# A change to a kernel

A Trainium2 kernel in raw Bass. Each change is traced through the code before it is run; then its result is given, and at the end why.

## The inputs

The reference program's inputs, by name, type and shape:

~~~text
x: float32 [16, 256, 256]
ctx_1024: float32 [16, 256, 256]
mask_Bx1x1xS2_fk0: float32 [16, 1, 1, 256]
L0_attn_Wq: float32 [256, 256]
L0_attn_bq: float32 [256]
L0_attn_Wk: float32 [256, 256]
L0_attn_bk: float32 [256]
L0_attn_Wv: float32 [256, 256]
L0_attn_bv: float32 [256]
L0_attn_Wo: float32 [256, 256]
L0_attn_bo: float32 [256]
L0_xattn_ln_g: float32 [256]
L0_xattn_ln_b: float32 [256]
L0_xattn_w_in: float32 [1024, 256]
L0_xattn_wp_w1: float32 [128, 256]
L0_xattn_wp_b1: float32 [128]
L0_xattn_wp_ln_g: float32 [128]
L0_xattn_wp_ln_b: float32 [128]
L0_xattn_wp_w2: float32 [3, 128]
L0_xattn_wp_b2: float32 [3]
L0_xattn_w_out: float32 [256, 1024]
L0_xattn_b_out: float32 [256]
L0_ffn_gate_w: float32 [8, 256]
L0_ffn_expert_bias: float32 [8]
L0_ffn_w_up: float32 [8, 1024, 256]
L0_ffn_w_down: float32 [8, 256, 1024]
L1_attn_Wq: float32 [256, 1024]
L1_attn_bq: float32 [1024]
L1_attn_Wk: float32 [256, 1024]
L1_attn_bk: float32 [1024]
L1_attn_Wv: float32 [256, 1024]
L1_attn_bv: float32 [1024]
L1_attn_Wo: float32 [1024, 256]
L1_attn_bo: float32 [256]
L1_xattn_Wq: float32 [256, 256]
L1_xattn_Wk: float32 [256, 256]
L1_xattn_Wv: float32 [256, 256]
L1_xattn_Wo: float32 [256, 256]
L1_ffn_gate_w: float32 [64, 256]
L1_ffn_gate_b: float32 [64]
L1_ffn_expert_w: float32 [64, 256, 256]
L1_ffn_expert_b: float32 [64, 256]
~~~

## The kernel

This version passes the check below. Parts that the changes do not touch are left out, as marked.

~~~python
from contextlib import ExitStack
import concourse.bass as bass
from concourse import mybir
F32 = mybir.dt.float32
F32R = mybir.dt.float32r
I32 = mybir.dt.int32
U32 = mybir.dt.uint32
ALU = mybir.AluOpType
ACT = mybir.ActivationFunctionType
AXIS = mybir.AxisListType
P = 128
BATCH = 16
SEQ = 256
DIM = 256
TPB = SEQ // P
KC = DIM // P
# ... lines 17 to 21 left out
    def __init__(self, engine, semaphore, base=0):
        self.engine, self.semaphore, self.base, self.count = engine, semaphore, base, 0
# ... lines 24 to 45 left out
def staged(engine, turn):
    turn(-2, 0, True, False, False)
    turn(-1, 1, True, True, False)
    for b in range(2):
        turn(b, b, True, True, True)
    with engine.Fori(1, BATCH // 2 - 1) as pair:
        for p in range(2):
            turn(2 * pair + p, p, True, True, True)
    turn(BATCH - 2, 0, False, True, True)
    turn(BATCH - 1, 1, False, False, True)
class Shared:
    def __init__(self, nc, ctx):
        sb = lambda name, shape, dt=F32: ctx.enter_context(nc.sbuf_tensor(name, shape, dt))
# ... lines 59 to 61 left out
        self.ident = sb("ident", [P, P])
# ... lines 63 to 82 left out
    sb = lambda name, shape, dt=F32: ctx.enter_context(nc.sbuf_tensor(f"{phase}_{name}", shape, dt))
    ps = lambda name, shape, dt=F32: ctx.enter_context(nc.psum_tensor(f"{phase}_{name}", shape, dt))
    def sem(name):
        USED.append(ctx.enter_context(nc.semaphore(f"{phase}_{name}")))
        return USED[-1]
# ... lines 88 to 95 left out
        sb = lambda ctx, name, shape: ctx.enter_context(nc.sbuf_tensor(f"early_{name}", shape, F32))
        sem = lambda ctx, name: ctx.enter_context(nc.semaphore(f"early_{name}"))
# ... lines 98 to 120 left out
        sb, ps, sem = alloc(nc, ctx, "load")
# ... lines 122 to 188 left out
def norm_scales(nc, sh, name, twice=False):
    with ExitStack() as ctx:
        sb, ps, sem = alloc(nc, ctx, name)
# ... lines 192 to 218 left out
def l0_attention(nc, sh, early, x0, scratch, zeros, s_cleared):
    with ExitStack() as ctx:
        sb, ps, sem = alloc(nc, ctx, "a0")
# ... lines 222 to 329 left out
        with nc.Block() as block:
# ... lines 331 to 398 left out
            def _(act):
# ... lines 400 to 419 left out
                def take_p(b, p):
                    act.wait_ge(s_pTp, b + 1)
                    act.copy(pT[:, p].rearrange("p j s -> p (j s)"), pT_ps[:].rearrange("p j s -> p (j s)")).then_inc(s_pT, 1)
# ... lines 423 to 435 left out
            def _(dve):
                def normalise(b, p):
                    wait_past(dve, s_xTp, b - 1)
                    for t in range(TPB):
                        last = dve.tensor_scalar(xn[:, p, t, :], sh.x[:, TPB * b + t, :], sh.stats[:, TPB * b + t, 0:1],
                                                 sh.rstd[:, bass.ds(TPB * b + t, 1)], ALU.subtract, ALU.mult)
                        last.then_inc(s_xn, 1) if t == TPB - 1 else None
# ... lines 443 to 501 left out
        bank = [ps(f"bank{n}", [P, 512]) for n in range(8)]
# ... lines 503 to 509 left out
        sb, ps, sem = alloc(nc, ctx, "x0w")
# ... lines 511 to 562 left out
def l0_cross_mixing(nc, sh, bank, early, w1, b1, g1, be1, w2, b2):
# ... lines 564 to 566 left out
    with ExitStack() as ctx:
        sb, ps, sem = alloc(nc, ctx, "x0m")
# ... lines 569 to 603 left out
        s_load, s_col = sem("loaded"), sem("w2_loaded")
        s_n, s_acc, s_ps, s_act, s_dve, s_one = (sem("normalised"), sem("batch_summed"), sem("in_psum"), sem("act_step"),
                                                 sem("dve_step"), sem("ones_ready"))
        with nc.Block() as block:
# ... lines 608 to 626 left out
            def _(pe):
# ... lines 628 to 651 left out
                for h in range(XH):
                    o = bank[h // 4][:, h % 4 * P:(h % 4 + 1) * P]
                    cols = slice(h * P, (h + 1) * P)
# ... lines 655 to 674 left out
                pe.transpose(bank[6][:, 0:XH], h1[:], sh.ident[0:XH, 0:XH]).then_inc(s_ps, 1)
# ... lines 676 to 683 left out
            def _(act):
                act.copy(wg[0][:], wgT[:]).then_inc(s_high, 1)
# ... lines 686 to 701 left out
            def _(dve):
# ... lines 703 to 782 left out
                dve.tensor_scalar(diag[:, 1, :], sh.ident[0:XH, 0:XH], wts[:, 1:2], None, ALU.mult).then_inc(s_dve, 1)
# ... lines 784 to 787 left out
def l0_cross_batches(nc, sh, bank, early):
# ... lines 789 to 794 left out
    COUNT = {"X": 1, "Y": 1, "F": 8, "A": 3, "T": 1, "B": 4, "G": 4, "R": 1, "O": 1}
# ... lines 796 to 803 left out
    with ExitStack() as ctx:
        sb, ps, sem = alloc(nc, ctx, "x0b")
# ... lines 806 to 831 left out
        filled = {k: sem(f"{k}_filled") for k in COUNT}
        drained = {k: sem(f"{k}_drained") for k in COUNT}
# ... lines 834 to 839 left out
        with nc.Block() as block:
# ... lines 841 to 872 left out
            def _(pe):
                def job(kind, n, b, p, prior):
# ... lines 875 to 934 left out
                    last.then_inc(filled[kind], 1)
# ... lines 936 to 956 left out
            def _(act):
                def tokens(b):
                    if isinstance(b, int) and b >= BATCH:
                        return
                    for kind, dst in (("X", xT), ("Y", cT)):
                        act.wait_ge(filled[kind], b + 1)
                        act.copy(dst[0][:].rearrange("p k s -> p (k s)"), bank[place[(kind, 0)]][:]).then_inc(high[kind], 1)
# ... lines 964 to 971 left out
                def turned(b, n):
                    act.wait_ge(filled["G"], 4 * b + n + 1)
                    act.copy(gT[0][:, 2 * n:2 * n + 2, :].rearrange("p h s -> p (h s)"), bank[place[("G", n)]][:]).then_inc(
                        high["G"], 1)
                def back(b, p, after):
                    for n in range(3):
                        act.wait_ge(filled["A"], 3 * b + n + 1)
# ... lines 979 to 988 left out
                    act.wait_ge(filled["T"], b + 1)
                    act.activation(t_sb[:], bank[place[("T", 0)]][:, 0:DIM], ACT.Copy, scale=ww[:]).then_inc(drained["T"], 1)
                    act.wait_ge(filled["R"], b + 1)
                    act.copy(rT[:], bank[place[("R", 0)]][:, 0:SEQ]).then_inc(drained["R"], 1)
                    for n in range(4):
                        act.wait_ge(filled["B"], 4 * b + n + 1)
                        act.copy(b_sb[0][:, 2 * n:2 * n + 2, :].rearrange("p h d -> p (h d)"), bank[place[("B", n)]][:]).then_inc(
# ... lines 996 to 1015 left out
            def _(dve):
                def normalise(b):
                    for t in range(TPB):
                        tile = TPB * b + t
                        dve.tensor_scalar(xn[:, t, :], sh.x[:, tile, :], sh.stats[:, tile, 0:1], sh.rstd[:, bass.ds(tile, 1)],
                                          ALU.subtract, ALU.mult)
                        ins = dve.tensor_scalar(cn[:, t, :], context[:, tile, :], c_stats[:, tile, 0:1],
                                                c_rstd[:, bass.ds(tile, 1)], ALU.subtract, ALU.mult)
                    ins.then_inc(s_norm, 1)
# ... lines 1025 to 1029 left out
                def front(b, p):
                    for n in range(2 * SIDES):
                        side, half = n // 2, n % 2
                        dve.wait_ge(filled["F"], 8 * b + n + 1)
                        dve.tensor_tensor(f[:, p, side, half * 512:(half + 1) * 512], bank[place[("F", n)]][:],
                                          fbias[:, half * 512:(half + 1) * 512], ALU.add).then_inc(drained["F"], 1)
                        if n == 1 and not (isinstance(b, int) and b == BATCH - 1):
                            dve.wait_ge(filled["X"], b + 1)
                            dve.wait_ge(filled["Y"], b + 1)
# ... lines 1039 to 1042 left out
                def scale(b, p, step):
# ... lines 1044 to 1058 left out
                    wait_past(dve, filled["A"], 3 * b)
# ... lines 1060 to 1078 left out
                def back(b, p):
                    o = bank[place[("O", 0)]]
                    dve.wait_ge(filled["O"], b + 1)
# ... lines 1082 to 1122 left out
class AttentionWeights:
    def __init__(self, nc, sh, ctx, Wq, bq, Wk, bk, Wv, bv, Wo, bo):
        self.ones = sh.ones
        self.nc, self.sources, self.biases, self.out_row = nc, (Wq, Wk, Wv, Wo), (bk, bq, bv), bo
        sb, ps, sem = alloc(nc, ctx, "a1w")
# ... lines 1128 to 1133 left out
        self.s_w, self.s_b, self.s_col = [sem(f"weight{n}_loaded") for n in range(4)], sem("bias_row_loaded"), sem("bias_columns_loaded")
        self.s_prep, self.s_bias, self.s_wlow, self.s_whigh = sem("prepared"), sem("bias_in_psum"), sem("weight_low"), sem("weight_high")
    def allocate(self, ctx):
        sb, ps, sem = alloc(self.nc, ctx, "a1p")
        nat = [sb(f"w{n}_nat", [P, KC, A1_INNER]) for n in range(3)] + [sb("wo_nat", [P, A1_PAIRS, DIM])]
# ... lines 1139 to 1142 left out
    def load(self, sp):
# ... lines 1144 to 1150 left out
        w, by, parts = self.splits[n]
# ... lines 1152 to 1154 left out
        w, by, parts = self.splits[n]
# ... lines 1156 to 1175 left out
def l1_attention(nc, sh, prepared):
    DH = A1_DIM
    PAIRS = A1_PAIRS
# ... lines 1179 to 1182 left out
    with ExitStack() as ctx:
        sb, ps, sem = alloc(nc, ctx, "a1")
# ... lines 1185 to 1209 left out
        filled = {k: sem(f"{k}_filled") for k in per_batch}
        high = {k: sem(f"{k}_high") for k in "XC"}
        drained = {k: sem(f"{k}_drained") for k in per_batch}
# ... lines 1213 to 1240 left out
        with nc.Block() as block:
            @block.tensor
            def _(pe):
# ... lines 1244 to 1271 left out
                def piece(i, kind, number, own, b):
# ... lines 1273 to 1296 left out
                    last.then_inc(filled[kind], 1)
# ... lines 1298 to 1312 left out
            def _(act):
# ... lines 1314 to 1322 left out
                def drain(i, kind, number, own):
# ... lines 1324 to 1326 left out
                    act.wait_ge(filled[kind], done(kind, number, own))
                    if kind == "X":
                        act.copy(xT[0][:, number, :], bank[:, 0:SEQ]).then_inc(high["X"], 1)
# ... lines 1330 to 1334 left out
                    elif kind == "V":
                        half, t = number // TPB, number % TPB
                        act.copy(v[:, t, half * HALF_V:(half + 1) * HALF_V], bank[:]).then_inc(drained["V"], 1)
                def take_out(b, h):
                    act.wait_ge(s_op, PAIRS * b + h + 1)
                    if h == 0:
                        wait_past(act, filled["W"], TPB * b)
                    act.copy(outT[0][:, h, :], o_ps[h % 2][:, 0:SEQ]).then_inc(s_ohigh, 1)
# ... lines 1343 to 1357 left out
            def _(pool):
                def normalise(b, h):
                    g = PAIRS * b + h
                    pool.wait_ge(s_rden, g + 1)
                    p = prob[:, h % RING].rearrange("p n t s -> p (n t) s")
                    scale_of = rden[:, h % RING].rearrange("p n t -> p (n t)").unsqueeze(2).broadcast_to([P, 2 * TPB, SEQ])
                    last = pool.tensor_tensor(p, p, scale_of, ALU.mult)
                    last.then_inc(s_prob, 1)
# ... lines 1366 to 1376 left out
            def _(dve):
                def normalise(b):
                    for t in range(TPB):
                        ins = dve.tensor_scalar(xn[:, t, :], sh.x[:, TPB * b + t, :], sh.stats[:, TPB * b + t, 0:1],
                                                sh.rstd[:, bass.ds(TPB * b + t, 1)], ALU.subtract, ALU.mult)
                    ins.then_inc(s_xn, 1)
# ... lines 1383 to 1398 left out
                def drain(i, kind, number, own):
# ... lines 1400 to 1410 left out
                    elif kind == "W":
                        t = number
                        dve.wait_ge(filled["W"], done(kind, number, own))
# ... lines 1414 to 1422 left out
                def batch(b):
                    for h in range(PAIRS):
# ... lines 1425 to 1441 left out
                        if h == 2 and live(b) and live(b + 1):
                            dve.wait_ge(filled["X"], per_batch["X"] * (b + 1))
# ... lines 1444 to 1447 left out
PAIRS = HEADS // 2
# ... lines 1449 to 1466 left out
        sb, ps, sem = alloc(nc, outer, "x1")
# ... lines 1468 to 1476 left out
def l1_cross_project(nc, sh, head_rows, ctx_in, mask, Wq, Wk, Wv, Wo, wo, v, sel, mask_col, qk, top_rows, s_fixed):
    with ExitStack() as ctx:
        sb, ps, sem = alloc(nc, ctx, "x1p")
        both = lambda name, shape: [sb(f"{name}_{part}", shape, F32R) for part in ("high", "low")]
        wq, wk, wv = both("wq", [P, KC, DIM]), both("wk", [P, KC, DIM]), both("wv", [P, KC, DIM])
        nat = sb("w_nat", [P, 4, KC, DIM])
# ... lines 1483 to 1492 left out
        s_w, s_mask, s_high, s_low = [sem(f"weight{n}_loaded") for n in range(4)], sem("mask_loaded"), sem("weight_high"), sem("weight_low")
        s_neg, s_split, s_colp, s_col, s_mark, s_rows = (sem("mask_scaled"), sem("mask_split"), sem("mask_columns_in_psum"),
# ... lines 1495 to 1499 left out
        s_tok = [sem(f"context{p}_loaded") for p in range(2)]
# ... lines 1501 to 1516 left out
        with nc.Block() as block:
            @block.sync
            def _(sp):
                for n, w in enumerate((Wq, Wk, Wv, Wo)):
                    sp.dma_start(nat[:, n], rows(w)).then_inc(s_w[n], 16)
# ... lines 1522 to 1525 left out
                sp.dma_start(head_rows.mask[0], mask_high[:].bitcast(F32)).then_inc(s_rows, 16)
                sp.dma_start(head_rows.mask[1], mask_low[:].bitcast(F32)).then_inc(s_rows, 16)
                def batch(b, p, ahead):
                    if not (isinstance(b, int) and b + 2 >= BATCH):
                        sp.wait_ge(s_cp, b + 1)
                        sp.dma_start(tok[:, p], tokens[:, bass.ds(TPB * b + 2 * TPB, TPB), :]).then_inc(s_tok[p], 16)
# ... lines 1532 to 1537 left out
                sp.wait_ge(s_rows, 32)
# ... lines 1539 to 1610 left out
            def _(act):
# ... lines 1612 to 1614 left out
                def high(dst, src, filled, b, done):
                    act.wait_ge(filled, b + 1)
                    act.copy(dst, src).then_inc(done, 1)
# ... lines 1618 to 1643 left out
            def _(dve):
                def normalise(b, p):
                    wait_past(dve, s_xp, b - 1)
                    for t in range(TPB):
                        ins = dve.tensor_scalar(xn[:, p, t, :], sh.x[:, TPB * b + t, :], sh.stats[:, TPB * b + t, 0:1],
                                                sh.rstd[:, bass.ds(TPB * b + t, 1)], ALU.subtract, ALU.mult)
                    ins.then_inc(s_xn, 1)
# ... lines 1651 to 1683 left out
def l1_cross_attend(nc, sh, head_rows, wo, v, sel, mask_col, qk, top_rows):
# ... lines 1685 to 1687 left out
    with ExitStack() as ctx:
        sb, ps, sem = alloc(nc, ctx, "x1a")
# ... lines 1690 to 1703 left out
        s_ld = [[sem(f"rows{p}{half}_loaded") for half in range(2)] for p in range(2)]
# ... lines 1705 to 1707 left out
        filled = {k: sem(f"{k}_filled") for k in kinds}
        drained = {k: sem(f"{k}_drained") for k in kinds}
# ... lines 1710 to 1730 left out
        with nc.Block() as block:
            @block.sync
            def _(sp):
                by_pair = head_rows.planes.rearrange("m b (i n e) s -> m n e (b i) s", n=2, e=XROWS)
                def load(b, p, half):
                    i0 = slice(half * HALF, (half + 1) * HALF)
                    for n in range(2):
                        for side in range(2):
                            for r, name in enumerate(ROWS_OF[side]):
                                at = 64 * n + XROWS * r
                                sp.dma_start(qk[p][at:at + XROWS, side, i0, :].bitcast(F32),
                                             by_pair[PLANE[name], n][:, bass.ds(PAIRS * b + half * HALF, HALF), :]).then_inc(s_ld[p][half], 16)
                        at = 64 * n + 3 * XROWS
                        sp.dma_start(qk[p][at:at + 2, 1, i0, :].bitcast(F32),
                                     head_rows.mask[:, bass.ds(b, 1), :].broadcast_to([2, HALF, SEQ])).then_inc(s_ld[p][half], 16)
# ... lines 1746 to 1756 left out
            def _(pe):
# ... lines 1758 to 1782 left out
                def piece(i, kind, number, own, p, b):
# ... lines 1784 to 1804 left out
                    elif kind == "O":
                        pe.wait_ge(drained["B"], QUADS * (own + 1))
                        for k in range(KC):
                            for t in range(TPB):
                                last = pe.transpose(bank[:, k * SEQ + t * P:k * SEQ + (t + 1) * P], out[:, p, t, k * P:(k + 1) * P],
                                                    sh.ident[:])
# ... lines 1811 to 1816 left out
                    last.then_inc(filled[kind], 1)
# ... lines 1818 to 1830 left out
                with pe.Fori(2, BATCH // 2) as pair:
# ... lines 1832 to 1836 left out
            def _(act):
                def exponents(b, p, h):
# ... lines 1839 to 1842 left out
                    if h % 2 == 0 and not (isinstance(b, int) and b == 0 and c < 2):
                        act.wait_ge(filled["P"], QUADS * b + c - 1)
# ... lines 1845 to 1848 left out
                def drain(i, kind, number, own):
                    bank = fill[i % 2]
                    if kind == "M":
                        act.wait_ge(filled["M"], done("M", number, own))
                        wait_past(act, s_st, PAIRS * own + HALF * (number - 1))
                        act.copy(mT[:, number, :], bank[:, 0:SEQ]).then_inc(drained["M"], 1)
                    elif kind == "P":
                        act.wait_ge(filled["P"], done("P", number, own))
                        wait_past(act, filled["B"], QUADS * own + number - 1)
                        act.copy(oT[:, number % 2, :], bank[:, 0:SEQ]).then_inc(drained["P"], 1)
                    elif kind == "O":
                        act.wait_ge(filled["O"], own + 1)
                        wait_past(act, s_olow, own)
                        act.copy(exact[:], bank[:])
                        wait_past(act, filled["W"], own)
                        act.copy(outT[0][:].rearrange("p k s -> p (k s)"), bank[:]).then_inc(drained["O"], 1)
# ... lines 1865 to 1875 left out
            def _(pool):
                def batch(b, p):
                    if live(b):
                        if not (isinstance(b, int) and b < 2):
                            pool.wait_ge(filled["P"], QUADS * (b - 1))
                        pool.tensor_copy(mask_now[:, p, :].unsqueeze(2), mask_col[:, :, bass.ds(b, 1)])
                        pool.tensor_copy(v_now[:, p].rearrange("p t r -> p (t r)"),
                                         v[:, bass.ds(b, 1)].rearrange("p a t r -> p (a t r)")).then_inc(s_vnow, 1)
# ... lines 1884 to 1889 left out
            def _(dve):
# ... lines 1891 to 1895 left out
                def split_top(b, half):
                    done_halves = 2 * b + half
                    dve.wait_ge(s_max, PAIRS * b + HALF * (half + 1))
                    wait_past(dve, filled["M"], done_halves - 1)
# ... lines 1900 to 1904 left out
                def drain(i, kind, number, own, p):
                    bank = fill[i % 2]
                    if kind == "B":
                        n = done("B", number, own)
                        dve.wait_ge(filled["B"], n)
                        wait_past(dve, filled["O"], own - 1)
# ... lines 1911 to 1917 left out
                    elif kind == "W":
                        dve.wait_ge(filled["W"], own + 1)
                        xb = sh.x[:, bass.ds(TPB * own, TPB), :].rearrange("p t d -> p (t d)")
# ... lines 1921 to 1935 left out
def doubling_sum(dve, step, src, spare, axis_slice, count):
    a, b = src, spare
    shift = 1
    while shift < count:
        dve.tensor_copy(axis_slice(b, 0, shift), axis_slice(a, 0, shift))
        step.then(dve.tensor_tensor(axis_slice(b, shift, count), axis_slice(a, shift, count),
                                    axis_slice(a, 0, count - shift), ALU.add))
# ... lines 1943 to 1949 stand in the diff
        gw = sb("gw", [E, DIM])
        gwT = sb("gwT", [P, KC, E])
        gb = sb("gb", [P, E])
        xn = sb("xn", [P, 2, TPB, DIM])
        xT = sb("xT", [P, 2, KC, SEQ])
        logits = sb("logits", [P, TILES, E])
        best = sb("best", [P, TILES, 8])
        best_at = sb("best_at", [P, TILES, 8], U32)
        expert = sb("expert", [P, TILES, 8])
        pick = [chosen if chosen is not None else sb("pick0", [P, TILES, E])] + [sb(f"pick{j}", [P, TILES, E]) for j in range(1, K)]
        both = sb("both", [P, TILES, E]) if K > 1 else pick[0]
        iota_e = sb("iota_e", [P, E])
        before = sb("before", [P, P])
# ... lines 1963 to 1969 left out
        iota_t = sb("iota_t", [tiles, 1])
        past = sb("past", [tiles, E])
        table_f = sb("table_f", [tiles, 1])
# ... lines 1973 to 1978 left out
        PAIRS = BATCH // 2
# ... lines 1980 to 1982 left out
        if beside:
            beside.allocate(ps, sem)
# ... lines 1985 to 1988 left out
        with nc.Block() as block:
            @block.sync
            def _(sp):
                sp.dma_start(gw[:], gate_w).then_inc(s_w, 16)
                sp.dma_start(gb[:], broadcast_row(gate_b)).then_inc(s_w, 16)
                if beside:
                    beside.load(sp)
                if load:
                    load(sp)
            @block.gpsimd
            def _(pool):
                exact = dict(allow_small_or_imprecise_dtypes=True)
                pool.iota(iota_e[:], [[1, E]], base=0, channel_multiplier=0, **exact).then_inc(s_const, 1)
                pool.iota(steps32[:], [[granule, TILES]], base=0, channel_multiplier=0, **exact).then_inc(s_const, 1)
# ... lines 2003 to 2008 left out
            def _(pe):
                pe.wait_ge(s_w, 32)
                for k in range(KC):
                    last = pe.transpose(c_ps[0][:, k * E:(k + 1) * E], gw[:, k * P:(k + 1) * P], sh.ident[0:E, 0:E])
                last.then_inc(s_cp, 1)
                def turn(b, p):
                    pe.wait_ge(s_n, b + 1)
                    wait_past(pe, s_t, b - 1)
                    for k in range(KC):
                        for t in range(TPB):
                            last = pe.transpose(t_ps[p][:, k * SEQ + t * P:k * SEQ + (t + 1) * P], xn[:, p, t, k * P:(k + 1) * P],
                                                sh.ident[:])
# ... lines 2021 to 2030 left out
                def pair(n):
                    turn(2 * n, 0)
                    turn(2 * n + 1, 1)
                    beside.turn(pe, n)
                    gate(2 * n, 0)
                    gate(2 * n + 1, 1)
                def step(b, p, a, m, z):
                    if m:
# ... lines 2039 to 2045 stand in the diff
                for n in range(NB):
                    last = pe.matmul(c_ps[n][:, 0:NW], sh.ones[:], flat[:, n * NW:(n + 1) * NW], start=True, stop=True)
                last.then_inc(s_cp, 1)
                pe.wait_ge(s_dve, 2)
                for n in range(NB):
                    last = pe.matmul(c_ps[n][:, 0:NW], before[:], flat[:, n * NW:(n + 1) * NW], start=True, stop=True)
                last.then_inc(s_cp, 1)
                pe.wait_ge(s_dve, 3)
                pe.transpose(t_ps[0][0:1, 0:tiles], table_f[:], sh.ident[0:tiles, 0:tiles]).then_inc(s_cp, 1)
            @block.scalar
            def _(act):
                def turned(b, p):
                    act.wait_ge(s_tp, b + 1)
                    act.copy(xT[:, p].rearrange("p k s -> p (k s)"), t_ps[p][:]).then_inc(s_t, 1)
                def pair(n):
# ... lines 2061 to 2070 stand in the diff
                    act.activation(weights[:].rearrange("p k t -> p (k t)"), weights[:].rearrange("p k t -> p (k t)"),
                                   ACT.Exp).then_inc(s_act, 1)
            @block.vector
            def _(dve):
                dve.wait_ge(s_cp, 1)
                dve.tensor_copy(gwT[:].rearrange("p k e -> p (k e)"), c_ps[0][:, 0:KC * E]).then_inc(s_dve, 1)
                def normalise(b, p):
                    wait_past(dve, s_tp, b - 1)
                    for t in range(TPB):
                        tile = TPB * b + t
                        last = dve.tensor_scalar(xn[:, p, t, :], sh.x[:, tile, :], sh.stats[:, tile, 0:1],
                                                 sh.rstd[:, bass.ds(tile, 1)], ALU.subtract, ALU.mult)
                    last.then_inc(s_n, 1)
                def take(b, p):
                    dve.wait_ge(s_lp, b + 1)
# ... lines 2086 to 2096 stand in the diff
                    if z:
                        take(b, p)
# ... lines 2099 to 2105 stand in the diff
                own = sem("own_step")
                step = Steps(dve, own)
                for t in range(TILES):
                    last = dve.max(best[:, t, :], logits[:, t, :])
                step.then(last)
                for t in range(TILES):
                    last = dve.max_index(best_at[:, t, :], best[:, t, :], logits[:, t, :])
# ... lines 2113 to 2123 left out
                if K > 1:
                    dve.tensor_tensor(expo[:], logits[:], best[:, :, 0].unsqueeze(2).broadcast_to([P, TILES, E]), ALU.subtract)
                    dve.tensor_tensor(weights[:], best[:, :, 0:K].rearrange("p t k -> p k t"),
# ... lines 2127 to 2141 left out
                step.then(dve.tensor_scalar(past[:], ends[0:tiles, :], iota_t[:, 0:1], None, ALU.is_le))
# ... lines 2143 to 2145 left out
                step.then(dve.tensor_scalar(need[:], need[:], float(granule), None, ALU.mult))
# ... lines 2147 to 2157 left out
                step.then(dve.tensor_copy(slots[:], slot_f[:]))
                dve.wait_ge(s_cp, 4)
                step.then(dve.tensor_copy(table[:], t_ps[0][0:1, 0:tiles]))
                if K > 1:
                    dve.wait_ge(s_act, 2)
                    step.then(dve.tensor_reduce(esum[:], expo[:], AXIS.X, ALU.add))
                    step.then(dve.tensor_reduce(wsum[:], weights[:].rearrange("p k t -> p t k"), AXIS.X, ALU.add))
# ... lines 2165 to 2221 stand in the diff
            dve.tensor_copy(downT[:, e, 2 * n:2 * n + 2, :].rearrange("p c d -> p (c d)"),
                            self.bank[n % self.banks][:]).then_inc(self.drained, 1)
def dispatch_programs(nc, sh, sem, top_k, slots, xs, scratch_tokens, sent_before):
    s_n, s_sent = sem("dispatch_normalised"), sh.sent
    def vector(dve, between=None):
        for t in range(TILES):
            n = t % BUFFERS
            if t >= BUFFERS:
                dve.wait_ge(s_sent[n], sent_before + 16 * top_k * (t // BUFFERS))
# ... lines 2231 to 2234 left out
    def pool(gp):
        for t in range(TILES):
            gp.wait_ge(s_n, t + 1)
            for j in range(top_k):
                gp.indirect_dma_start(scratch_tokens, bass.IndirectOffsetOnAxis(ap=slots[:, j, t:t + 1], axis=0),
                                      xs[:, t % BUFFERS, :], None).then_inc(s_sent[t % BUFFERS], 16)
        for n in range(BUFFERS):
            gp.wait_ge(s_sent[n], sent_before + 16 * top_k * TILES // BUFFERS)
    return vector, pool
class ExpertRows:
    def __init__(self, nc, experts, up, down):
        self.up = nc.dram_tensor("up_rows", [experts * P, up], F32, kind="Internal").ap()
        self.down = nc.dram_tensor("down_rows", [experts * P, down], F32, kind="Internal").ap()
def l0_experts(nc, sh, outer, scratch, rows_of, gate_w, expert_bias, w_up, w_down):
    E, K, I = 8, 2, 1024
    IC = I // P
    GROUP = 2 * P
    NP = (2 * BATCH * SEQ + E * (GROUP - 1)) // GROUP
    sb, ps, sem = alloc(nc, outer, "e0")
    slots = sb("slots", [P, K, TILES], U32)
    weights = sb("weights", [P, K, TILES])
    table = sb("table", [1, NP], I32)
    with ExitStack() as ctx:
# ... lines 2258 to 2275 stand in the diff
                block.gpsimd(pool)
                block.sync(down.load)
                @block.tensor
                def _(pe):
                    for e in range(E):
# ... lines 2281 to 2288 stand in the diff
                                      downT[:, e].rearrange("p c d -> p (c d)")).then_inc(s_rows, 16)
                    act.wait_ge(s_rows, 16 * 2 * E)
                @block.vector
                def _(dve):
                    vector(dve, lambda t: down.take(dve, t // per, downT) if t % per == per - 1 else None)
    l0_experts_tiles(nc, sh, scratch, rows_of, table, E, NP)
    return slots, weights, NP * GROUP
def l0_experts_tiles(nc, sh, scratch, rows_of, table, E, NP):
    I = 1024
    IC = I // P
    W = KC * I
    TOK = 2 * P
    BANKS = 4
    with ExitStack() as ctx:
        sb, ps, sem = alloc(nc, ctx, "e0x")
# ... lines 2304 to 2306 left out
        up_raw = sb("up_raw", [P, 2, KC, I])
        down_raw = sb("down_raw", [P, 2, IC, DIM])
        up_w = both("up_w", [P, 2, KC, I])
        down_w = both("down_w", [P, 2, IC, DIM])
        h = sb("h", [P, BANKS, 2 * TOK])
        hT = both("hT", [P, 2, IC, TOK])
# ... lines 2313 to 2327 left out
        def over_groups(engine, step):
            for i in range(-2, 2):
                step(i, i % 2)
            with engine.Fori(1, (NP - UNROLLED) // 2) as pair:
# ... lines 2332 to 2336 left out
        def there(i):
            return not isinstance(i, int) or 0 <= i < NP
        def loads(i, p):
            return 16 * (i // 2 + 1) if isinstance(i, int) else 8 * (i - p) + 16
        with nc.Block() as block:
            @block.sync
            def _(sp):
                def fetch_x(i, p):
                    sp.dma_start(xg[:, p], tokens[:, bass.ds(2 * i, 2), :]).then_inc(s_x[p], 16)
                def expert(i):
                    return sp.value_load(table[0:1, bass.ds(i, 1)], min_val=0, max_val=E - 1)
                def fetch_up(i, p, after=0):
                    e = expert(i)
                    if not isinstance(after, int) or after:
                        sp.wait_ge(s_ul, after)
                    sp.dma_start(up_raw[:, p].rearrange("p k i -> p (k i)"), rows_of.up[bass.ds(e * P, P), :]).then_inc(s_u[p], 16)
                def fetch_down(i, p, after=0):
                    e = expert(i)
                    if not isinstance(after, int) or after:
                        sp.wait_ge(s_dl, after)
                    sp.dma_start(down_raw[:, p].rearrange("p c d -> p (c d)"),
                                 rows_of.down[bass.ds(e * P, P), :]).then_inc(s_d[p], 16)
# ... lines 2359 to 2363 left out
                def step(i, p):
# ... lines 2365 to 2370 left out
                    if there(i):
                        sp.wait_ge(s_y, i + 1)
                        sp.dma_start(results[:, bass.ds(2 * i, 2), :], y[:, p]).then_inc(s_st[p], 16)
# ... lines 2374 to 2377 left out
            def _(pe):
                def turn(i, p):
                    pe.wait_ge(s_x[p], loads(i, p))
                    wait_past(pe, s_t, i)
                    for k in range(KC):
                        for t in range(2):
                            last = pe.transpose(t_ps[:, k * TOK + t * P:k * TOK + (t + 1) * P], xg[:, p, t, k * P:(k + 1) * P],
                                                sh.ident[:])
                    last.then_inc(s_tp, 1)
                def up(i, p):
# ... lines 2388 to 2396 left out
                def down(i, p):
# ... lines 2398 to 2400 left out
                    for t in range(2):
                        last = split_product(pe, y_ps[p][:, t * DIM:(t + 1) * DIM],
                                             [([a[:, p, c, t * P:(t + 1) * P] for a in hT], [w[:, p, c, :] for w in down_w])
                                              for c in range(IC)])
                    last.then_inc(s_yp, 1)
                def step(i, p):
                    if there(i + 2):
                        turn(i + 2, p)
                    if there(i + 1):
                        up(i + 1, 1 - p)
# ... lines 2411 to 2414 left out
            def _(act):
                def front(i, p):
                    act.wait_ge(s_tp, i + 1)
                    act.copy(xT[0][:, p].rearrange("p k s -> p (k s)"), t_ps[:]).then_inc(s_xh, 1)
                    act.wait_ge(s_u[p], loads(i, p))
                    for k in range(KC):
                        act.copy(up_w[0][:, p, k, :], up_raw[:, p, k, :]).then_inc(s_uh, 1)
                def down_high(i, p):
                    act.wait_ge(s_d[p], loads(i, p))
                    wait_past(act, s_yp, i - 1)
                    for k in range(KC):
                        half = slice(k * IC // 2, (k + 1) * IC // 2)
                        act.copy(down_w[0][:, p, half, :], down_raw[:, p, half, :]).then_inc(s_dh, 1)
                def gelu(i, p):
                    for n in range(BANKS):
# ... lines 2430 to 2433 left out
                        act.copy(hT[0][:, p, 2 * n:2 * n + 2, :].rearrange("p c s -> p (c s)"), h[:, n, :]).then_inc(s_hh, 1)
# ... lines 2435 to 2479 left out
def l0_experts_combine(nc, sh, scratch, slots, weights, rows_used, following):
    K = 2
# ... lines 2482 to 2484 left out
    with ExitStack() as ctx:
        sb, ps, sem = alloc(nc, ctx, "e0c")
# ... lines 2487 to 2499 left out
        with nc.Block() as block:
# ... lines 2501 to 2503 left out
            def _(pool):
                for t in range(TILES):
# ... lines 2506 to 2508 left out
                    for j in range(K):
                        pool.indirect_dma_start(ya[:, n, j, :], None, scratch.results[0:rows_used, :],
                                                bass.IndirectOffsetOnAxis(ap=slots[:, j, t:t + 1], axis=0)).then_inc(s_got[n], 16)
            @block.scalar
            def _(act):
                def first(g):
                    if g >= OUTS:
                        act.wait_ge(s_done, g - OUTS + 1)
                    for t in range(g * G, (g + 1) * G):
                        n = t % GATHERS
                        act.wait_ge(s_got[n], 16 * K * (t // GATHERS + 1))
                        act.activation(out[:, g % OUTS, t % G, :], ya[:, n, 0, :], ACT.Copy,
                                       scale=weights[:, 0, t:t + 1]).then_inc(s_first, 1)
# ... lines 2522 to 2582 left out
def l1_experts(nc, sh, scratch, gate_w, gate_b, expert_w, expert_b, result, sent, gathered):
    E, K = 64, 1
    NT = MAX_TILES
    D = 8
    with ExitStack() as outer:
        sb, ps, sem = alloc(nc, outer, "e1")
        slots = sb("slots", [P, K, TILES], U32)
        table = sb("table", [1, NT], I32)
        chosen = sb("chosen", [P, TILES, E])
        eb = sb("eb", [E, DIM])
        s_ew = sem("experts_loaded")
        with ExitStack() as ctx:
# ... lines 2595 to 2605 left out
            vector, pool = dispatch_programs(nc, sh, sem, K, slots, xs, scratch.tokens, sent)
# ... lines 2607 to 2629 left out
            with nc.Block() as block:
                @block.sync
                def _(sp):
                    for n in range(D):
                        sp.dma_start(xg[:, n, :], scratch.tokens[n * P:(n + 1) * P, :]).then_inc(s_ld[n], 16)
                    def tile(i, n, turn):
                        if not (isinstance(i, int) and i >= NT - D):
                            sp.wait_ge(s_tp, i + 1)
                            sp.dma_start(xg[:, n, :], scratch.tokens[bass.ds((i + D) * P, P), :]).then_inc(s_ld[n], 16)
# ... lines 2639 to 2662 left out
                def _(act):
                    def turned(i, n):
                        act.wait_ge(s_tp, i + 1)
                        act.copy(xgT[:, n % 2].rearrange("p k s -> p (k s)"), t_ps[n % 2][:, 0:KC * P]).then_inc(s_t, 1)
                    def tile(i, n, turn):
# ... lines 2668 to 2670 left out
                        act.dma_start(scratch.results[bass.ds(i * P, P), :], y[:, n, :]).then_inc(s_st[n], 16)
# ... lines 2672 to 2682 left out
        with ExitStack() as ctx:
# ... lines 2684 to 2692 left out
            GROUP = 4
            with nc.Block() as block:
                @block.gpsimd
                def _(pool):
                    for t in range(TILES):
# ... lines 2698 to 2700 left out
                        pool.indirect_dma_start(y[:, n, :], None, scratch.results,
                                                bass.IndirectOffsetOnAxis(ap=slots[:, 0, t:t + 1], axis=0)).then_inc(s_got[n], 16)
                @block.tensor
                def _(pe):
                    for t in range(TILES):
                        if t >= 2:
                            pe.wait_ge(s_c, t - 1)
                        pe.transpose(c_ps[t % 2][0:E, 0:P], chosen[:, t, :], sh.ident[:]).then_inc(s_cp, 1)
# ... lines 2709 to 2713 left out
                def _(act):
                    for t in range(TILES):
                        act.wait_ge(s_cp, t + 1)
                        act.copy(pickT[:, t % 2, :], c_ps[t % 2][0:E, 0:P]).then_inc(s_c, 1)
# ... lines 2718 to 2727 left out
                def _(sp):
                    for t in range(0, TILES, GROUP):
                        sp.wait_ge(s_sum, t + GROUP)
                        sp.dma_start(dst[:, t:t + GROUP, :], sh.x[:, t:t + GROUP, :]).then_inc(s_out, 16)
                    sp.wait_ge(s_out, 16 * TILES // GROUP)
def decoder(nc, x, ctx_1024, mask_Bx1x1xS2_fk0, L0_attn_Wq, L0_attn_bq, L0_attn_Wk, L0_attn_bk, L0_attn_Wv, L0_attn_bv,
# ... lines 2734 to 2738 left out
    with ExitStack() as ctx:
        sh = Shared(nc, ctx)
# ... lines 2741 to 2761 left out
        with ExitStack() as first_experts:
            chosen = l0_experts(nc, sh, first_experts, scratch, expert_rows, L0_ffn_gate_w, L0_ffn_expert_bias, L0_ffn_w_up, L0_ffn_w_down)
# ... lines 2764 to 2802 left out
~~~

## The check

Each version is built for the chip and then run in the instruction-level simulator with its race detector on. The run must end, and the outputs must be finite and agree with the reference within bounds. A version can fail by a data race, a semaphore race, a deadlock, NaN or inf, wrong values, a read of memory that it has not written, or a refusal by the build. The simulator fills memory that was never written with NaN and refuses most reads of bytes that still belong to an earlier tile.

## Change 1, to the kernel above

~~~diff
--- before.py
+++ after.py
@@ -1943,7 +1943,7 @@
         a, b = b, a
         shift *= 2
     return a
-def route(nc, sh, name, experts, top_k, tiles, gate_w, gate_b, slots, weights, table, chosen, beside=None, beside_out=None, load=None, granule=P):
+def route(nc, sh, name, experts, top_k, tiles, gate_w, gate_b, slots, weights, table, chosen, beside=None, beside_out=None, beside_rows=None, load=None, granule=P):
     E, K = experts, top_k
     with ExitStack() as ctx:
         sb, ps, sem = alloc(nc, ctx, name)
@@ -2039,7 +2039,11 @@
                         gate(b + 1, 1 - p)
                     if a:
                         turn(b + 2, p)
-                over_pairs(pe, pair) if beside else staged(pe, step)
+                if beside:
+                    for n in range(PAIRS):
+                        pair(n)
+                else:
+                    staged(pe, step)
                 pe.wait_ge(s_const, 4)
                 pe.wait_ge(s_pick, 1)
                 flat = both[:].rearrange("p t e -> p (t e)")
@@ -2061,10 +2065,15 @@
                     turned(2 * n, 0)
                     turned(2 * n + 1, 1)
                     beside.take(act, n, beside_out)
+                    beside.store(act, n, beside_out, *beside_rows)
                 def step(b, p, a, m, z):
                     if a:
                         turned(b + 2, p)
-                over_pairs(act, pair) if beside else staged(act, step)
+                if beside:
+                    for n in range(PAIRS):
+                        pair(n)
+                else:
+                    staged(act, step)
                 if K > 1:
                     act.wait_ge(s_neg, 1)
                     act.activation(expo[:], expo[:], ACT.Exp).then_inc(s_act, 1)
@@ -2086,11 +2095,11 @@
                     dve.tensor_tensor(logits[:, bass.ds(TPB * b, TPB), :], l_ps[p][:, 0:TPB * E].rearrange("p (t e) -> p t e", e=E),
                                       gb[:].unsqueeze(1).broadcast_to([P, TPB, E]), ALU.add).then_inc(s_l, 1)
                 def pair(n):
+                    if n < PAIRS - 1:
+                        normalise(2 * n + 2, 0)
+                        normalise(2 * n + 3, 1)
                     take(2 * n, 0)
                     take(2 * n + 1, 1)
-                    if not (isinstance(n, int) and n == PAIRS - 1):
-                        normalise(2 * n + 2, 0)
-                        normalise(2 * n + 3, 1)
                 def step(b, p, a, m, z):
                     if a:
                         normalise(b + 2, p)
@@ -2099,7 +2108,8 @@
                 if beside:
                     normalise(0, 0)
                     normalise(1, 1)
-                    over_pairs(dve, pair)
+                    for n in range(PAIRS):
+                        pair(n)
                 else:
                     staged(dve, step)
                 dve.wait_ge(s_l, BATCH)
@@ -2165,57 +2175,54 @@
                     step.then(dve.scalar_tensor_tensor(wsum[:], esum[:], 1e-6, wsum[:], ALU.mult, ALU.add))
                     step.then(dve.reciprocal(wsum[:], wsum[:]))
                     step.then(dve.tensor_tensor(weights[:], weights[:], wsum[:].unsqueeze(1).broadcast_to([P, K, TILES]), ALU.mult))
-def over_pairs(engine, pair):
-    pair(0)
-    with engine.Fori(1, BATCH // 2 - 1) as n:
-        pair(n)
-    pair(BATCH // 2 - 1)
 class TurnedWeights:
     FILLS = 4
+    COPIES = 2
     def __init__(self, sh, name, w, nat, banks):
         self.sh, self.name, self.w, self.nat, self.banks = sh, name, w, nat, banks
         self.experts = w.shape[0]
     def allocate(self, ps, sem):
         self.bank = [ps(f"{self.name}_ps{n}", [P, 512]) for n in range(self.banks)]
-        self.loaded = [sem(f"{self.name}_loaded{half}") for half in range(2)]
+        self.loaded = [[sem(f"{self.name}{copy}_loaded{half}") for half in range(2)] for copy in range(self.COPIES)]
         self.filled, self.drained = sem(f"{self.name}_in_psum"), sem(f"{self.name}_turned")
     def load(self, sp):
-        for half in range(2):
-            sp.dma_start(*self.half_of(0, half)).then_inc(self.loaded[half], 16)
-        with sp.Fori(1, self.experts) as e:
+        for e in range(self.experts):
             for half in range(2):
-                sp.wait_ge(self.filled, self.FILLS * e + 2 * half - 2)
-                sp.dma_start(*self.half_of(e, half)).then_inc(self.loaded[half], 16)
+                if e >= self.COPIES:
+                    sp.wait_ge(self.filled, self.FILLS * (e - self.COPIES) + 2 * half + 2)
+                sp.dma_start(*self.half_of(e, half)).then_inc(self.loaded[e % self.COPIES][half], 16)
     def turn(self, pe, e):
         for n in range(self.FILLS):
             if n % 2 == 0:
-                pe.wait_ge(self.loaded[n // 2], 16 * (e + 1))
-            if n >= self.banks or not (isinstance(e, int) and e == 0):
+                pe.wait_ge(self.loaded[e % self.COPIES][n // 2], 16 * (e // self.COPIES + 1))
+            if n >= self.banks or e > 0:
                 pe.wait_ge(self.drained, self.FILLS * e + n + 1 - self.banks)
             for c in range(4):
-                last = pe.transpose(self.bank[n % self.banks][:, c * P:(c + 1) * P], self.block(n, c), self.sh.ident[:])
+                last = pe.transpose(self.bank[n % self.banks][:, c * P:(c + 1) * P], self.block(e, n, c), self.sh.ident[:])
             last.then_inc(self.filled, 1)
 class TurnedUp(TurnedWeights):
     def half_of(self, e, half):
         chunks = self.w.shape[1] // P
         w = self.w.rearrange("e (c p) d -> p (e c) d", p=P)
-        return (self.nat[:, half * chunks // 2:(half + 1) * chunks // 2, :],
-                w[:, bass.ds(e * chunks + half * (chunks // 2), chunks // 2), :])
-    def block(self, n, c):
-        return self.nat[:, n // 2 * 4 + c, n % 2 * P:(n % 2 + 1) * P]
+        return (self.nat[:, e % self.COPIES, half * chunks // 2:(half + 1) * chunks // 2, :],
+                w[:, e * chunks + half * (chunks // 2):e * chunks + (half + 1) * (chunks // 2), :])
+    def block(self, e, n, c):
+        return self.nat[:, e % self.COPIES, n // 2 * 4 + c, n % 2 * P:(n % 2 + 1) * P]
     def take(self, act, e, upT):
         for n in range(self.FILLS):
             act.wait_ge(self.filled, self.FILLS * e + n + 1)
-            act.copy(upT[:, bass.ds(e, 1), n % 2, n // 2 * 512:(n // 2 + 1) * 512].rearrange("p a d -> p (a d)"),
-                     self.bank[n % self.banks][:]).then_inc(self.drained, 1)
+            act.copy(upT[:, e, n % 2, n // 2 * 512:(n // 2 + 1) * 512], self.bank[n % self.banks][:]).then_inc(self.drained, 1)
+    def store(self, act, e, upT, rows_of_up, s_rows):
+        act.wait_ge(self.drained, self.FILLS * (e + 1))
+        act.dma_start(rows_of_up[e * P:(e + 1) * P, :], upT[:, e].rearrange("p k i -> p (k i)")).then_inc(s_rows, 16)
 class TurnedDown(TurnedWeights):
     def half_of(self, e, half):
         chunks, cols = self.w.shape[1] // P, self.w.shape[2] // 2
         w = self.w.rearrange("e (c p) d -> p (e c) d", p=P)
         cols = slice(half * cols, (half + 1) * cols)
-        return self.nat[:, :, cols], w[:, bass.ds(e * chunks, chunks), cols]
-    def block(self, n, c):
-        return self.nat[:, c % 2, (2 * n + c // 2) * P:(2 * n + c // 2 + 1) * P]
+        return self.nat[:, e % self.COPIES, :, cols], w[:, e * chunks:(e + 1) * chunks, cols]
+    def block(self, e, n, c):
+        return self.nat[:, e % self.COPIES, c % 2, (2 * n + c // 2) * P:(2 * n + c // 2 + 1) * P]
     def take(self, dve, e, downT):
         for n in range(self.FILLS):
             dve.wait_ge(self.filled, self.FILLS * e + n + 1)
@@ -2258,18 +2265,18 @@
         sb, ps, sem = alloc(nc, ctx, "e0w")
         upT = sb("upT", [P, E, KC, I])
         downT = sb("downT", [P, E, IC, DIM])
+        s_rows = sem("rows_written")
         with ExitStack() as prep:
             sb, ps, sem = alloc(nc, prep, "e0p")
-            up_nat = sb("up_nat", [P, IC, DIM])
+            up_nat = sb("up_nat", [P, TurnedUp.COPIES, IC, DIM])
             route(nc, sh, "e0r", E, K, NP, gate_w, expert_bias, slots, weights, table, None,
-                  TurnedUp(sh, "up", w_up, up_nat, 2), upT, granule=GROUP)
+                  TurnedUp(sh, "up", w_up, up_nat, 2), upT, (rows_of.up, s_rows), granule=GROUP)
         with ExitStack() as send:
             sb, ps, sem = alloc(nc, send, "e0s")
             xs = sb("xs", [P, BUFFERS, DIM])
-            down_nat = sb("down_nat", [P, KC, I])
+            down_nat = sb("down_nat", [P, TurnedDown.COPIES, KC, I])
             down = TurnedDown(sh, "down", w_down, down_nat, 4)
             down.allocate(ps, sem)
-            s_rows = sem("rows_written")
             vector, pool = dispatch_programs(nc, sh, sem, K, slots, xs, scratch.tokens, 0)
             per = TILES // E
             with nc.Block() as block:
@@ -2281,8 +2288,6 @@
                         down.turn(pe, e)
                 @block.scalar
                 def _(act):
-                    for e in range(E):
-                        act.dma_start(rows_of.up[e * P:(e + 1) * P, :], upT[:, e].rearrange("p k i -> p (k i)")).then_inc(s_rows, 16)
                     for e in range(E):
                         act.wait_ge(down.drained, down.FILLS * (e + 1))
                         act.dma_start(rows_of.down[e * P:(e + 1) * P, :],
~~~

### Trace

1. The hunks, in order.
- `route` gains `beside_rows`, placed before `load`.
- PE: `over_pairs` becomes a Python loop over `PAIRS` = 8.
- ACT: the same loop, plus `beside.store` after `beside.take`. It waits on `drained`, reads `upT`, writes `rows_of.up` and increments `s_rows`.
- DVE: within a pair both `normalise` calls move before both `take` calls. Touches `xn`, `logits`, `s_tp`, `s_lp`, `s_n`, `s_l`. Its loop is unrolled too.
- `TurnedWeights`: two copies of `nat`, four `loaded` semaphores, static `e`. Touches `load`, `turn`, `half_of`, `block`, `take`, and adds `store`.
- `l0_experts`: `s_rows` moves to the `e0w` scope, and `up_nat` and `down_nat` double.
- The later block loses its eight `rows_of.up` DMAs.

2. Signature and names. The l0 call passes `None, TurnedUp(...), upT, (rows_of.up, s_rows), granule=GROUP`, so `beside_rows` gets the pair. `*beside_rows` unpacks to `rows_of_up, s_rows`, matching `store(self, act, e, upT, rows_of_up, s_rows)`. With `beside` None, `staged` runs and `beside_rows` is never unpacked. The l1 call is left out, so whether it names `load=` cannot be read. `PAIRS = BATCH // 2` is local to `route`, giving 8, which equals E; the module's `HEADS // 2` is shadowed. No printed line still uses `over_pairs`.

3. `load` against `turn` for up. e=0 and e=1 load without waits into `nat[:, 0]` and `nat[:, 1]`. At e=2, half 0 waits `filled` >= 4*0+0+2 = 2 and overwrites chunks 0 to 3 of copy 0. Fills n=0 and n=1 of e=0 read `n // 2 * 4 + c` = 0..3 there, and they are the first two increments. Half 1 waits 4; fills 2 and 3 read chunks 4..7. At e=7, half 1 waits 4*5+2+2 = 24, exactly all fills of e=5, the previous user of copy 1. The Trainium skill's page "TensorE: Matmul & The Clock Gate" says matmuls start and end in program order, so a count on the last transpose covers the earlier ones.

4. Can two DMAs share one `loaded` semaphore in flight? `loaded[e % 2][half]` takes e=0,2,4,6 or 1,3,5,7. `turn` waits 16*(e//2+1): e=0 and e=1 wait 16, e=2 waits 32, e=7 waits 64. The load of e=2 is issued only after fills of e=0, which themselves waited for 16. One DMA per semaphore at a time, so the partial-count hazard described in "DMA: Bandwidth & Descriptors" does not arise.

5. PSUM reuse. For up, banks = 2. e=0, n=0 and 1 skip the wait; n=2 waits `drained` >= 1; e=1, n=0 waits 4+0+1-2 = 3, meaning fills 0, 1 and 2 are drained, and fill 2 used bank 0. e=7, n=3 waits 30, and fill 29 used bank 1. Right. `take` writes `upT[:, e, n % 2, n // 2 * 512:...]`, shape [P, 512], from a [P, 512] bank, the same place as the old `bass.ds(e, 1)` form after its rearrange.

6. Down. `half_of` fills columns 0..511 or 512..1023 of `nat[:, e % 2]`; `block` reads column block `2 * n + c // 2`: n=0,1 give blocks 0..3 and n=2,3 give 4..7. The waits 4(e-2)+2 and +4 match these halves. The source `w[:, e * chunks:(e + 1) * chunks, cols]` is [P, 2, 512], as is the destination. With four banks, e=1, n=0 waits `drained` >= 1. DVE calls `down.take` with e = t // 4 at t = 3, 7, ..., 31, so all eight experts are drained.

7. `store`. ACT copies four fills of expert e, each incrementing `drained`, then waits `drained` >= 4(e+1): 4 for e=0, 20 for e=4, 32 for e=7. Only ACT increments it, so all copies have completed before the DMA reads `upT[:, e]`. Later copies write other e, so no write meets the outgoing reads. ACT is an HWDGE issuer and this is a plain fp32 copy. Source [P, 2048] meets DRAM rows e*128..e*128+127 of width KC*I = 2048.

8. Who waits for these stores? `s_rows` gets 8*16 = 128 in `route` and 8*16 = 128 from the down rows. The remaining wait is `16 * 2 * E` = 256, which needs every increment. No smaller wait exists. It precedes the end of the block before `l0_experts_tiles`, which reads `rows_of.up`. Could a store outlive its source? `upT` belongs to the `e0w` scope, not `prep`, so xs and `down_nat` may reuse `up_nat` only. `up_nat` is last read by PE; ACT drained those fills before the block ended. Any clearing of `USED` semaphores between blocks is in omitted lines.

9. DVE reorder. Pair 0: `normalise(2, 0)` waits `s_tp` for 1, so transposes of batch 0 have left `xn[:, 0]`; `normalise(3, 1)` waits for 2. PE reaches both since `s_n` is already 2 from the calls before the loop. Then `take(0)`. Pair 3: `normalise(8)` waits 7, PE `turn(6)` needs `s_n` >= 7, given in DVE pair 2. Pair 7 skips `normalise`; `take(14)` and `take(15)` end with `s_l` = 16, satisfying `dve.wait_ge(s_l, BATCH)`.

10. Did the old order protect `l_ps[p]`? Formerly `take(2n)` preceded `normalise(2n+2)`, so PE's `s_n` wait also implied the bank was read. Now PE can pass `turn(2n+2)` before `take(2n)`. `gate` is left out, so is its own `s_l` wait there? The passing `staged` path serves l1: DVE step b runs `normalise(b + 2)` before `take(b)`, and PE runs `gate(b + 2)` after a turn that only needs that normalise. That order has no implied protection either, so `gate`, the same function, must carry it.

11. Cycle of waits. PE turn(2n), turn(2n+1) need ACT's turned copies from pair n-1. PE `beside.turn(n)` needs ACT `take(n)`, which follows turned(2n), turned(2n+1), already filled. PE gates then need `xT` and `take(2n-2)`, `take(2n-1)`. These follow normalise(2n), normalise(2n+1), whose inputs are PE turns of pair n-1. SP loading e needs fills of e-2 only. `store` waits on nothing but ACT's own copies. `xT[:, p]` is rewritten after `s_tp` from a turn queued behind the older gate. No cycle closes.

12. Space. `up_nat` grows from 8 to 16 KiB. Alongside: `upT` 64, `downT` 64, `sh.x` 32, `xn` 4, `xT` 4, `gw` 1, logits/best/best_at/expert 4, picks and `both` 3, ident, ones and `before` about 1.5. That is about 193.5 KiB against roughly 208 usable. The other buffers are omitted; those printed nearby are about 1 KiB or smaller, so an exact total cannot be formed. The later block adds only 8 KiB to a smaller set.

13. Weighing. No printed line shows a fault. The riskiest new access is the ACT DMA reading `upT[:, e]` and running across the block boundary; `act.wait_ge(self.drained, self.FILLS * (e + 1))` closes its start and `act.wait_ge(s_rows, 16 * 2 * E)` its end. Residual risks are the unseen part of the space total and the unseen `gate` and l1 call. The forecast is that it passes.

Verdict before the run: it passes the check (chance of passing: 87 in 100).

### Result

The version passed the check. It also gave the right result on a Trainium2 chip.

## Why change 1 passed

A near version failed with a semaphore race:

~~~text
SemaphoreRace: PE (I-4528) waits for semaphore $204 e0r_up_loaded0 >= 16, which can be met by SP (I-4475) (incremented it to 16) and also by SP (I-4477) (incremented it to 32): on hardware the wait may pass after either.
~~~

From that version to this one:

~~~diff
--- before.py
+++ after.py
@@ -2184,5 +2184,5 @@
     def allocate(self, ps, sem):
         self.bank = [ps(f"{self.name}_ps{n}", [P, 512]) for n in range(self.banks)]
-        self.loaded = [sem(f"{self.name}_loaded{half}") for half in range(2)]
+        self.loaded = [[sem(f"{self.name}{copy}_loaded{half}") for half in range(2)] for copy in range(self.COPIES)]
         self.filled, self.drained = sem(f"{self.name}_in_psum"), sem(f"{self.name}_turned")
     def load(self, sp):
@@ -2191,9 +2191,9 @@
                 if e >= self.COPIES:
                     sp.wait_ge(self.filled, self.FILLS * (e - self.COPIES) + 2 * half + 2)
-                sp.dma_start(*self.half_of(e, half)).then_inc(self.loaded[half], 16)
+                sp.dma_start(*self.half_of(e, half)).then_inc(self.loaded[e % self.COPIES][half], 16)
     def turn(self, pe, e):
         for n in range(self.FILLS):
             if n % 2 == 0:
-                pe.wait_ge(self.loaded[n // 2], 16 * (e + 1))
+                pe.wait_ge(self.loaded[e % self.COPIES][n // 2], 16 * (e // self.COPIES + 1))
             if n >= self.banks or e > 0:
                 pe.wait_ge(self.drained, self.FILLS * e + n + 1 - self.banks)
~~~

The easiest place to break was the prefetch. Once `nat` has two copies, `load` skips its wait for e=0 and e=1 (`if e >= self.COPIES:`), so two DMAs for the same half are in flight together.

The near version sent both to `self.loaded[half]`. Its message says that PE's wait for `e0r_up_loaded0 >= 16` can be met by I-4475 (to 16) or I-4477 (to 32). From the code, these are the half-0 loads of e=0 and e=1, the first two DMAs that increment that semaphore. The message says that the wait may pass after either, and the skill page on DMA gives the reason: a DMA's increment of 16 is up to 16 separate +1 writes, so two DMAs in flight can fill one count before the first has landed.

Here `self.loaded[e % self.COPIES][half]` gives each copy and half its own semaphore, and the wait is `16 * (e // self.COPIES + 1)`. The next DMA on that semaphore waits for `filled` >= `self.FILLS * (e - self.COPIES) + 2 * half + 2`. For e=2, half 0, that is 2: two fills that come after PE's own wait for 16. So one DMA at a time counts there, and the same `filled` wait protects the bytes of `nat`.

The moved row stores are held by `act.wait_ge(self.drained, self.FILLS * (e + 1))` at the start and by `16 * 2 * E` = 256 at the end.

The trace in hindsight. The forecast was right, and step 4 decided it: one DMA at a time per `loaded` semaphore, which is exactly what the near version lacked.

Step 8 is false where it says xs and `down_nat` "may reuse `up_nat` only". The buffers that `route` allocates in its own `ExitStack`, such as `xn` and `xT`, are free by then too. The conclusion stands, since `upT` lives in the `e0w` scope.

Step 10 inferred a wait in the left-out `gate` from the `staged` order. Step 12's sum of 193.5 KiB recounts correctly but lacks omitted buffers, and step 2 left the l1 call open. The pass settles that the kernel fits, that the l1 call binds and that no race was found on `l_ps` in the simulator; the chip run gave the right result too.

To carry over. When a load gains a second buffer so that two DMAs can be in flight, check that each slot has its own completion semaphore, that the wait counts only that slot's loads, and that the increment of the slot's next load is ordered after that wait or after the increments that the wait counts.
